# A change to a kernel

A Trainium2 kernel in raw Bass. Each change is traced through the code before it is run; then its result is given, and at the end why.

## The inputs

The reference program's inputs, by name, type and shape:

~~~text
x: float32 [50000, 128]
src: int32 [50000]
dst: int32 [50000]
edge_attr_70: float32 [50000, 70]
edge_weight: float32 [50000]
L0_gnn_W_self0: float32 [128, 128]
L0_gnn_W_neigh0: float32 [128, 128]
L0_gnn_b0: float32 [128]
L0_gnn_W_self1: float32 [128, 128]
L0_gnn_W_neigh1: float32 [128, 128]
L0_gnn_b1: float32 [128]
L1_gnn_Wf: float32 [449, 128]
L1_gnn_bf: float32 [128]
L1_gnn_Wq: float32 [128, 128]
L1_gnn_Wk: float32 [128, 128]
L1_gnn_Wa: float32 [128, 1]
L1_gnn_Wu: float32 [128, 128]
L1_gnn_bu: float32 [128]
L2_gnn_W: float32 [128, 128]
L2_gnn_b: float32 [128]
L2_gnn_bn_gamma: float32 [128]
L2_gnn_bn_beta: float32 [128]
L2_gnn_ln_gamma: float32 [128]
L2_gnn_ln_beta: float32 [128]
L3_gnn_W: float32 [3, 128, 128]
L3_gnn_b: float32 [3, 128]
~~~

## The kernel

This version passes the check below. Parts that the changes do not touch are left out, as marked.

~~~python
from contextlib import ExitStack
import concourse.bass as bass
from concourse import mybir
F32 = mybir.dt.float32
BF16 = mybir.dt.bfloat16
F16 = mybir.dt.float16
I32 = mybir.dt.int32
ALU = mybir.AluOpType
ACT = mybir.ActivationFunctionType
AX = mybir.AxisListType
P = 128
N_REAL = 50000
D = 128
TILES = 392
NP = TILES * P
STEPS = 2 * TILES
GT = 4
GROUPS = TILES // GT
RING = 7
SPARE = 16
HALF = 4
REGION = 8
# ... lines 23 to 28 stand in the diff
DEPTH = GT
AHEAD = 2
EPS = 1e-5
WARM = 16
CHUNKS = [(c * P, min(P, TILES - c * P)) for c in range((TILES + P - 1) // P)]
class Signal:
    def __init__(self, handle, base=WARM):
        self.sem, self.base = handle, base
    def at(self, n):
        return n + self.base
    def advance(self, n):
# ... lines 40 to 43 left out
    def mark(self, ins):
        ins.then_inc(self.counter.sem, 1)
        self.n += 1
        return self.counter.at(self.start + self.n)
    def wait(self, value=None):
        self.eng.wait_ge(self.counter.sem, self.counter.at(self.start + self.n) if value is None else value)
class Signals:
    def __init__(self, make):
# ... lines 52 to 66 left out
        self.out_ready = sig("out_ready")
# ... lines 68 to 71 left out
        self.part_ready = sig("part_ready")
# ... lines 73 to 77 left out
        self.k_ready = sig("k_ready")
        self.q_ready = sig("q_ready")
        self.prod_ready = sig("prod_ready")
        self.u_ready = sig("u_ready")
        self.um_ready = sig("um_ready")
        self.a_ready = sig("a_ready")
        self.g_ready = sig("g_ready")
        self.z_ready = sig("z_ready")
        self.first_add = sig("first_add")
        self.second_add = sig("second_add")
# ... lines 88 to 93 stand in the diff
    def sb(name, shape, dt=F32):
        return ctx.enter_context(nc.sbuf_tensor(name, shape, dt))
    def sig(name, base=WARM):
        return Signal(ctx.enter_context(nc.semaphore(name)), base)
    def dram(name, shape, dt=F32):
        return nc.dram_tensor(name, shape, dt, kind="Internal").ap()
    k.ps = ctx.enter_context(nc.psum_tensor("ps", [P, 8, 512], F32))
    k.ident = sb("ident", [P, P])
    k.iota = sb("iota", [P, P])
    k.w = {n: sb("w_" + n, [P, P]) for n in
# ... lines 104 to 113 left out
    k.rel = {o: sb("rel_" + o, [P, STEPS + SPT]) for o in ("dst", "src")}
    k.keep = {o: sb("keep_" + o, [P, STEPS + SPT]) for o in ("dst", "src")}
    k.weight = sb("weight_dst", [P, STEPS + SPT])
    k.idx = {o: sb("idx_" + o, [P, TILES + SLOTS], I32) for o in ("dst", "src")}
    k.edge_src = sb("edge_src", [P, TILES + SLOTS], I32)
    k.edge_dst = sb("edge_dst", [P, TILES + SLOTS], I32)
    k.ctl_slot = {o: sb("ctl_slot_" + o, [1, STEPS], I32) for o in ("dst", "src")}
    k.ctl_out = {o: sb("ctl_out_" + o, [1, 2, STEPS // 2], I32) for o in ("dst", "src")}
    k.ctl_ready = {o: sb("ctl_ready_" + o, [1, STEPS // REGION], I32) for o in ("dst", "src")}
    k.ctl_free = {o: sb("ctl_free_" + o, [1, GROUPS], I32) for o in ("dst", "src")}
    k.ctl_step = sb("ctl_step", [1, STEPS // REGION, 2, REGION], I32)
    k.ctl_need = sb("ctl_need", [1, STEPS // REGION, 5], I32)
    k.ctl_added = sb("ctl_added", [1, GROUPS], I32)
    k.ctl_last = sb("ctl_last", [1, GROUPS], I32)
# ... lines 128 to 131 left out
    k.table = [dram(f"table{n}", [NP, D]) for n in range(2)]
    k.agg = dram("agg", [NP + SPARE * P, D])
    k.agg_src = dram("agg_src", [NP + SPARE * P, ZW])
# ... lines 135 to 137 left out
    k.rec = {"dst": dram("rec_dst", [NP, 4]), "src": dram("rec_src", [NP, 2])}
# ... lines 139 to 152 left out
def constants_and_loads(k, ins):
# ... lines 154 to 170 left out
        to = k.b_row[name] if name in k.b_row else k.b[name][:, 0, :]
        loads.append((to[:, :], b.partition_broadcast(P)))
    sp_loads = loads[len(k.act_store):]
    first = k.sp_store + k.sp_dma + k.sp_second
    sp_signals = first + [k.sp_second[n % RING] for n in range(len(sp_loads) - len(first))]
    for signal in k.act_store + sp_signals:
        signal.advance(16)
    with ExitStack() as ctx:
        lane_i = ctx.enter_context(nc.sbuf_tensor("lane_i", [P, P], I32))
        diff_i = ctx.enter_context(nc.sbuf_tensor("diff_i", [P, P], I32))
# ... lines 181 to 183 left out
        def _(sp):
            for signal, (to, of) in zip(sp_signals, sp_loads):
                sp.dma_start(to, of).then_inc(signal.sem, 16)
            for signal in first:
# ... lines 188 to 195 left out
        def _(pool):
            pool.iota(lane_i[:, :], pattern=[[1, P]], base=0, channel_multiplier=0).then_inc(made, 1)
            pool.iota(diff_i[:, :], pattern=[[1, P]], base=0, channel_multiplier=-1).then_inc(made, 1)
            for n, signal in enumerate(k.pool_dma + k.pool_pair):
# ... lines 200 to 207 left out
        def _(dve):
            dve.wait_ge(made, 2)
            dve.tensor_copy(k.iota[:, :], lane_i[:, :])
            dve.tensor_scalar(k.ident[:, :], diff_i[:, :], 0.0, None, ALU.is_equal)
            dve.memset(k.eps[:, :], EPS)
            for signal in first + k.act_store:
# ... lines 214 to 219 left out
def prepare(k, ins):
    with ExitStack() as ctx:
        starts = {o: ctx.enter_context(k.nc.sbuf_tensor("starts_" + o, [P, TILES + 1], F32))
                  for o in ("src", "dst")}
        order_edges(k, ins, starts)
        for n, o in enumerate(("src", "dst")):
            plan_steps(k, n, o, starts[o])
def order_edges(k, ins, starts):
    nc, s = k.nc, k.s
    keys = ("src", "dst")
    with ExitStack() as ctx:
        def sb(name, shape, dt=F32):
            return ctx.enter_context(nc.sbuf_tensor(name, shape, dt))
        def sem(name):
# ... lines 234 to 241 stand in the diff
        ew_part = [sb(f"ew_part{n}", [P, TILES]) for n in range(3)]
        rest = [sb(f"ew_rest{n}", [P, TILES]) for n in range(2)]
        bins_i = sb("bins_i", [P, TILES + 1], I32)
        edge_i = sb("edge_i", [P, TILES], I32)
        bins = sb("bins", [P, TILES + 1], F16)
        lanes = sb("lanes", [P, P], F16)
        tri_i = sb("tri_i", [P, P], I32)
        before = sb("before", [P, P], BF16)
        from_on = sb("from_on", [P, P], BF16)
        onehot = sb("onehot_tile", [P, DEPTH, 2, TILES], BF16)
        lane_hot = sb("lane_hot", [P, DEPTH, 4, P], BF16)
        products = sb("products", [P, 2, GT, TILES], BF16)
        rec = {"dst": sb("recs_dst", [P, TILES, 4]), "src": sb("recs_src", [P, TILES, 2])}
        pos = sb("pos", [P, 2, 2, GT])
        pos_i = sb("pos_i", [P, 2, 2, GT], I32)
        pos_t = sb("pos_t", [P, 2, 2, GT], I32)
        pos_l = sb("pos_l", [P, 2, 2, GT], I32)
        place = sb("place", [P, 2, 2, GT], I32)
        staged = {"dst": sb("staged_dst", [P, 2, GT, 4]), "src": sb("staged_src", [P, 2, GT, 2])}
        iotas, loaded, prepared = sem("iotas"), sem("loaded"), sem("prepared")
        count_ps = {"src": k.ps[:, 0, 0:TILES + 1], "dst": k.ps[:, 1, 0:TILES + 1]}
        deg_ps = [k.ps[:, 2, 0:TILES], k.ps[:, 3, 0:TILES]]
        with nc.Block() as block:
            @block.sync
            def _(sp):
                sp.dma_start(k.edge_src[:, 0:TILES], ins["src"].rearrange("(p t) -> p t", p=P)).then_inc(loaded, 16)
                sp.dma_start(k.edge_dst[:, 0:TILES], ins["dst"].rearrange("(p t) -> p t", p=P)).then_inc(loaded, 16)
# ... lines 269 to 275 left out
            @block.vector
            def _(dve):
                c = Chain(k.dve_chain, dve)
                dve.wait_ge(iotas, 3)
                dve.tensor_copy(bins[:, :], bins_i[:, :])
                dve.tensor_copy(lanes[:, :], bins_i[:, 0:P])
                dve.tensor_scalar(before[:, :], tri_i[:, :], 0.0, None, ALU.is_gt)
                dve.tensor_scalar(from_on[:, :], tri_i[:, :], 0.0, None, ALU.is_le)
                dve.tensor_copy(rec["src"][:, :, 1], edge_i[:, :])
                dve.memset(rec["dst"][:, :, 3], 0.0)
                for o in keys:
# ... lines 287 to 296 stand in the diff
                c.wait()
                for o in keys:
# ... lines 299 to 305 stand in the diff
                c.wait()
                c.mark(dve.tensor_copy(part_b[:, :], rest[0][:, :]))
                c.wait()
                c.mark(dve.tensor_copy(ew_part[1][:, :], part_b[:, :]))
                c.wait()
                c.mark(dve.tensor_tensor(rest[1][:, :], rest[0][:, :], ew_part[1][:, :], ALU.subtract))
                c.wait()
                c.mark(dve.tensor_copy(part_b[:, :], rest[1][:, :]))
                c.wait()
                ins_ = c.mark(dve.tensor_copy(ew_part[2][:, :], part_b[:, :]))
# ... lines 316 to 318 left out
        tile_starts(k, keys, tile_i, bins, count_ps, starts)
        hot_ready, lane_ready, ranks_ready, weighted_ready = s.onehot_ready, s.part_ready, s.mm_done, s.w_ready
        ranked, counted = s.acc_done, s.step_done
        with nc.Block() as block:
            @block.vector
            def _(dve):
                per = 6
                def tile_hot(t, b, n, used):
                    if used:
                        dve.wait_ge(counted.sem, counted.at(t - (DEPTH - 1)))
                    dve.tensor_scalar(onehot[:, b, n, :], bins[:, 0:TILES], tile_f[keys[n]][:, bass.ds(t, 1)],
                                      None, ALU.is_equal).then_inc(hot_ready.sem, 1)
                def lanes_hot(t, b):
                    dve.tensor_scalar(lane_hot[:, b, 0, :], lanes[:, :], lane_f[:, bass.ds(t, 1)], None,
                                      ALU.is_equal).then_inc(lane_ready.sem, 1)
                def group(g, half, first):
                    c = Chain(k.dve_chain, dve, g, per)
                    for q in range(GT):
                        t = g * GT + q
                        ahead, b = t + AHEAD, (q + AHEAD) % DEPTH
                        if q == 0 and not first:
                            dve.wait_ge(k.pool_pair[half].sem, scattered(g, half))
                        for n, o in enumerate(keys):
                            dve.wait_ge(ranks_ready.sem, ranks_ready.at(t * 2 + n + 1))
                            dve.tensor_tensor_reduce(
                                products[:, n, q, :], onehot[:, q, n, :], count_ps[o][:, 0:TILES], 1.0, 0.0,
                                ALU.mult, ALU.add, pos[:, half, n, q:q + 1]).then_inc(ranked.sem, 1)
                        if q == GT - 1:
                            dve.wait_ge(ranked.sem, ranked.at((g + 1) * GT * 2))
                            c.mark(dve.tensor_copy(pos_i[:, half, :, :], pos[:, half, :, :]))
                            for o in keys:
                                c.mark(dve.tensor_copy(staged[o][:, half, :, :], rec[o][:, bass.ds(g * GT, GT), :]))
                        used = not first or q >= DEPTH - AHEAD
                        tile_hot(ahead, b, 0, used)
                        if q == GT - 1:
                            c.wait()
                            c.mark(dve.tensor_scalar(pos_t[:, half, :, :], pos_i[:, half, :, :], 7, None,
                                                     ALU.arith_shift_right))
                            c.mark(dve.tensor_scalar(pos_l[:, half, :, :], pos_i[:, half, :, :], 127, None,
                                                     ALU.bitwise_and))
# ... lines 359 to 361 left out
                    c.mark(dve.scalar_tensor_tensor(place[:, half, :, :], pos_l[:, half, :, :], float(TILES),
                                                    pos_t[:, half, :, :], ALU.mult, ALU.add))
# ... lines 364 to 372 left out
                with dve.Fori(1, GROUPS // 2) as it:
# ... lines 374 to 389 left out
            def _(act):
                with act.Fori(0, TILES // DEPTH) as it:
                    for b in range(DEPTH):
                        t = it * DEPTH + b
                        act.wait_ge(lane_ready.sem, lane_ready.at(t + 1))
                        for part in range(3):
                            act.activation(lane_hot[:, b, 1 + part, :], lane_hot[:, b, 0, :], ACT.Copy,
                                           scale=ew_part[part][:, bass.ds(t, 1)]).then_inc(weighted_ready.sem, 1)
# ... lines 398 to 401 left out
            def _(pe):
                def degrees(t, b, first):
                    for part in range(4):
# ... lines 405 to 408 left out
                        mm = pe.matmul(deg_ps[min(part, 1)], lane_hot[:, b, part, :], onehot[:, b, 1, :],
                                       start=first and part < 2, stop=True, skip_group_check=True)
                    mm.then_inc(counted.sem, 1)
                def tile(t, b, first):
                    for n, o in enumerate(keys):
                        if not (first and b == 0):
                            pe.wait_ge(ranked.sem, ranked.at(t * 2 + n - 1))
                            pe.matmul(count_ps[o][:, 0:TILES], from_on[:, :], onehot[:, (b - 1) % DEPTH, n, :],
                                      start=False, stop=True, skip_group_check=True)
                        pe.wait_ge(hot_ready.sem, hot_ready.at(t * 2 + n + 1))
                        pe.matmul(count_ps[o][:, 0:TILES], before[:, :], onehot[:, b, n, :], start=False,
                                  stop=True, skip_group_check=True).then_inc(ranks_ready.sem, 1)
                    if not (first and b == 0):
                        degrees(t - 1, (b - 1) % DEPTH, first and b == 1)
# ... lines 423 to 451 left out
def tile_starts(k, keys, tile_i, bins, count_ps, starts):
    nc, s = k.nc, k.s
    LOW = 16
    JOINT = 4
    HIGH = P // JOINT
    PARTS = 7
    cut = TILES // PARTS
    with ExitStack() as ctx:
        def sb(name, shape, dt=F32):
            return ctx.enter_context(nc.sbuf_tensor(name, shape, dt))
# ... lines 462 to 464 left out
        first_i, first = sb("first_i", [P, LOW], I32), sb("first_f", [P, LOW])
        counts = sb("counts", [P, 2, LOW])
        bins_f = sb("bins_f", [P, TILES + 1])
        after = sb("after", [P, 4, TILES + 1])
        ones = sb("ones_starts", [P, P])
        counted, tiles_made, starts_done = (ctx.enter_context(nc.semaphore(n)) for n in (
            "highs_lows_counted", "tiles_made", "starts_done"))
        with nc.Block() as block:
# ... lines 473 to 476 left out
            def _(dve):
# ... lines 478 to 503 left out
                for n in range(2):
                    dve.wait_ge(s.step_done.sem, s.step_done.at(2 * PARTS - 1 + n))
                    for block_ in range(JOINT):
                        lanes = slice(block_ * HIGH, (block_ + 1) * HIGH)
# ... lines 508 to 510 left out
                for n in range(2):
                    for l in range(LOW):
                        if n * LOW + l >= 4:
                            dve.wait_ge(s.mm_done.sem, s.mm_done.at(n * LOW + l - 3))
                        dve.tensor_scalar(after[:, l % 4, :], bins_f[:, :], first[:, l:l + 1],
                                          counts[:, n, l:l + 1], ALU.is_gt, ALU.mult
                                          ).then_inc(s.part_ready.sem, 1)
# ... lines 518 to 522 left out
            def _(pe):
                def count(part, first):
                    for n in range(2):
                        pe.wait_ge(s.onehot_ready.sem, s.onehot_ready.at(part * 2 + n + 1))
                        for m in range(0, cut, JOINT):
                            mm = pe.matmul(k.ps[:, 4 + n, 0:JOINT * LOW],
# ... lines 529 to 531 left out
                        mm.then_inc(s.step_done.sem, 1)
# ... lines 533 to 535 left out
                for n, o in enumerate(keys):
                    for l in range(LOW):
                        pe.wait_ge(s.part_ready.sem, s.part_ready.at(n * LOW + l + 1))
                        pe.matmul(count_ps[o], ones[:, :], after[:, l % 4, :], start=(l == 0), stop=True,
                                  skip_group_check=True).then_inc(s.mm_done.sem, 1)
# ... lines 541 to 544 left out
def plan_steps(k, number, o, starts):
    nc, s = k.nc, k.s
    with ExitStack() as ctx:
        def sb(name, shape, dt=F32):
            return ctx.enter_context(nc.sbuf_tensor(f"{name}_{o}", shape, dt))
        def sem(name):
            return ctx.enter_context(nc.semaphore(f"{name}_{o}"))
# ... lines 552 to 558 left out
        last = sb("last", [P, 2, 4])
# ... lines 560 to 565 left out
        ones = sb("ones_f", [P, P])
# ... lines 567 to 580 left out
        with nc.Block() as block:
            @block.sync
            def _(sp):
                sp.dma_start(recs[:, :, :], k.rec[o].rearrange("(p t) c -> p t c", p=P)).then_inc(loaded, 16)
                sp.wait_ge(last_ready, 1)
                for c in range(4):
                    sp.dma_start(k.last_step_dram[number, c * P:(c + 1) * P].rearrange("(p a) -> p a", a=1),
                                 last[:, 0, c:c + 1]).then_inc(last_out, 16)
# ... lines 589 to 730 left out
            def _(pe):
                pe.wait_ge(loaded, 16)
                for v, value in enumerate(values):
                    for n, (first, size) in enumerate(CHUNKS):
                        mm = pe.transpose(k.ps[0:size, v, n * P:(n + 1) * P], value[:, first:first + size],
                                          k.ident[:, :])
                    mm.then_inc(transposed, 1)
                pe.wait_ge(ready, 1)
                pe.wait_ge(copied, 1)
                for h in range(2):
                    cut = slice(h * half, (h + 1) * half)
                    jobs = [(2, ones, gt), (4, node_t, chosen)] + ([(6, w_t, chosen)] if o == "dst" else [])
                    for bank, lhs, rhs in jobs:
                        for n, (_, size) in enumerate(CHUNKS):
                            l = ones[0:size, :] if lhs is ones else lhs[0:size, n, :]
                            mm = pe.matmul(k.ps[:, bank + h, 0:half], l, rhs[0:size, n, cut],
                                           start=(n == 0), stop=(n == len(CHUNKS) - 1))
                mm.then_inc(summed, 1)
# ... lines 749 to 755 left out
def sum_over_nodes(k, o, table, width, out, weighted=False):
# ... lines 757 to 762 left out
    with ExitStack() as ctx:
        def sb(name, shape, dt=F32):
            return ctx.enter_context(nc.sbuf_tensor(k.name(name), shape, dt))
        ring = sb("ring", [P, SLOTS * width])
# ... lines 767 to 804 left out
        def _(dve):
# ... lines 806 to 814 left out
            with dve.Fori(0, turns) as it:
# ... lines 816 to 819 left out
                for half in range(SPT // HALF):
# ... lines 821 to 826 left out
                    for n in range(HALF):
# ... lines 828 to 831 left out
                        dve.scalar_tensor_tensor(acc[:, q, 0:cols], acc[:, (q - 1) % SPT, 0:cols],
                                                 keep[:, q:q + 1], k.ps[:, q % 8, 0:cols],
                                                 ALU.mult, ALU.add).then_inc(s.acc_done.sem, 1)
# ... lines 835 to 871 left out
        def _(act):
            def stage_columns(step, region):
# ... lines 874 to 877 left out
                act.copy(keep[:, cut], k.keep[o][:, bass.ds(step, REGION)]).then_inc(s.cols_staged.sem, 1)
# ... lines 879 to 918 left out
def fold_layers(k):
    nc = k.nc
    with ExitStack() as ctx:
        def sb(name, shape):
            return ctx.enter_context(nc.sbuf_tensor(name, shape, F32))
        turned = sb("turned", [P, 4, P])
        two = sb("w_two", [P, P])
        turns_done, turns_copied, two_done, two_copied, rows_done, rows_copied = (
            ctx.enter_context(nc.semaphore(n)) for n in
            ("turns_done", "turns_copied", "two_done", "two_copied", "rows_done", "rows_copied"))
        with nc.Block() as block:
            @block.tensor
            def _(pe):
                for n, m in enumerate((k.w["g0"], k.w["g1"], k.b_row["g0"], k.b_row["g1"])):
                    mm = pe.transpose(k.ps[:, 0, n * P:(n + 1) * P], m[:, :], k.ident[:, :])
                mm.then_inc(turns_done, 1)
# ... lines 935 to 953 left out
def graph_pass(k, table, out, out_scale, row=None, tiles=None, weighted=False):
# ... lines 955 to 957 left out
    UNROLL = 2 * RING
    LEAD = 5
    BLOCK = GT * D
# ... lines 961 to 965 left out
    with ExitStack() as ctx:
        def sb(name, shape, dt=F32):
            return ctx.enter_context(nc.sbuf_tensor(k.name(name), shape, dt))
        ring = sb("ring", [P, (SLOTS + 1) * D])
# ... lines 970 to 972 left out
        addend, total = (sb(n, [P, (RING + 1) * BLOCK]) for n in ("addend", "total")) if adds_to else (None, sums)
# ... lines 974 to 1009 left out
        def _(dve):
# ... lines 1011 to 1015 left out
            with dve.Fori(0, STEPS // HOTS) as it:
# ... lines 1017 to 1019 left out
                for region in range(2):
                    need = nc.values_load_multi_w_load_instructions(
                        k.ctl_need[0:1, bass.ds(it * 2 + region, 1), :].rearrange("a m c -> a (m c)"),
                        engines=[dve.engine], min_val=0, max_val=RING * BLOCK,
                        skip_runtime_bounds_check_because="worked out by plan_steps, waits are masked below")[1]
                    dve.wait_ge(s.tiles_ready.sem, s.tiles_ready.at(need[0] & 1023))
                    for half in range(2):
# ... lines 1027 to 1045 left out
                        dve.tensor_tensor(total[:, at], sums[:, at], addend[:, at], ALU.add).then_inc(added.sem, 1)
# ... lines 1047 to 1051 left out
        def _(pe):
            for b in range(8):
                mm = pe.matmul(k.ps[:, b, 0:D], k.ident[:, :], k.ident[:, :], start=True, stop=True,
                               skip_group_check=True)
            mm.then_inc(opened, 1)
            flat = k.ps.rearrange("p b d -> p (b d)")
            with pe.Fori(0, STEPS // HOTS) as it:
                hots = pe.snap(it * (HOTS // HALF) + s.onehot_ready.base)
                for region in range(2):
# ... lines 1061 to 1065 left out
                    for q in range(REGION):
                        if q % HALF == 0:
                            pe.wait_ge(s.onehot_ready.sem, hots + (region * 2 + q // HALF + 1))
                        pe.matmul(flat[:, bass.ds(banks[q], D)], hot[:, region * REGION + q, :],
                                  ring[:, bass.ds(slots[q], D)], start=False, stop=True,
                                  skip_group_check=True).then_inc(s.step_done.sem, 1)
        @block.scalar
        def _(act):
# ... lines 1074 to 1078 left out
            def begin(lap, n):
                r = n % RING
                act.wait_ge(k.sp_dma[r].sem, k.sp_dma[r].at((lap * 2 + n // RING + 1) * (16 * loads)))
                first = (n % 2) * GT
                act.copy(k.ps[:, first:first + GT, 0:D], seed[:, r]).then_inc(seeded.sem, 1)
            def end(lap, n):
                full = act.value_load(k.ctl_last[0:1, bass.ds(lap * UNROLL + n, 1)], min_val=0, max_val=STEPS)
                act.wait_ge(s.step_done.sem, s.step_done.at(full))
# ... lines 1087 to 1098 left out
            def turn(lap, n, more):
                end(lap, n)
                if more > 1:
                    begin(lap, n + 2)
                if more and row is not None:
                    constants(lap, n + 1)
            with act.Fori(0, laps - 1) as lap:
                for n in range(UNROLL):
                    turn(lap, n, 2)
            for n in range(UNROLL):
                turn(laps - 1, n, UNROLL - 1 - n)
        @block.sync
        def _(sp):
            def load(lap, n):
# ... lines 1113 to 1116 left out
                sp.dma_start(seed[:, r], rows(table, at, GT)).then_inc(k.sp_dma[r].sem, 16)
                if tiles is not None:
                    sp.dma_start(block_of(addend, r), rows(tiles, at, GT)).then_inc(k.sp_dma[r].sem, 16)
            def store(lap, n):
                r = n % RING
                if adds_to:
                    turns = sp.value_load(k.ctl_added[0:1, bass.ds(lap * UNROLL + n, 1)], min_val=1, max_val=STEPS)
# ... lines 1124 to 1127 left out
                sp.dma_start(rows(out, (lap * UNROLL + n) * GT, GT), block_of(total, r)
# ... lines 1129 to 1131 left out
            with sp.Fori(0, laps - 1) as lap:
# ... lines 1133 to 1153 left out
class Turn:
    def __init__(self, loop, g, r, it, n):
        self.loop, self.g, self.r, self.it, self.n = loop, g, r, it, n
    @property
    def b(self):
        return self.r % 2
    @property
    def done(self):
        return self.loop.count(self.n + 1)
    @property
    def prior(self):
        return self.loop.count(self.n)
    @property
    def free(self):
        return self.loop.count(self.n if self.r == 0 else self.n - 1)
    @property
    def slot_before(self):
        return self.loop.count(self.n + 1 - RING)
    def landed(self, dmas):
        return self.loop.rounds(self.loop.k.sp_dma[self.r].base, dmas, (self.n - self.r) // RING + 1)
    def gathered(self, dmas):
        return self.loop.rounds(self.loop.k.pool_dma[self.r].base, dmas, (self.n - self.r) // RING + 1)
    def rounds_of(self, signals, dmas):
        return self.loop.rounds(signals[self.r].base, dmas, (self.n - self.r) // RING)
    def stored(self, dmas):
        return self.loop.rounds(self.loop.k.pool_dma[self.r].base, dmas, (self.n - self.r) // RING)
class Round:
    def __init__(self, k, eng, it):
        self.k, self.eng, self.it, self.known = k, eng, it, {}
    def value(self, key, make):
        if isinstance(self.it, int):
            return make()
        if key not in self.known:
            self.known[key] = self.eng.snap(make())
        return self.known[key]
    def count(self, n):
        first = self.value("first", lambda: self.it * RING + self.k.top)
        return first if n == 0 else self.value(n, lambda: first + n)
    def rounds(self, base, dmas, more):
        return self.value((base, dmas, more), lambda: (self.it + more) * (16 * dmas) + base)
def by_groups(k, eng, *parts):
    def turn(loop, r, ends):
        for lag, part in parts:
            n = r - lag
            if not ends or 0 <= loop.it * RING + n < GROUPS:
                part(Turn(loop, loop.it * RING + n, n % RING, loop.it + n // RING, n))
    first = Round(k, eng, 0)
    for r in range(RING):
        turn(first, r, True)
    with eng.Fori(1, GROUPS // RING) as it:
        loop = Round(k, eng, it)
        for r in range(RING):
            turn(loop, r, False)
    end = Round(k, eng, GROUPS // RING)
    for r in range(max(lag for lag, _ in parts)):
        turn(end, r, True)
def node_pass(k, loads, stores, engines, tallies, used_up=()):
    nc, s = k.nc, k.s
    counted = k.s.all + [signal for pair in k.norm_signals for signal in pair]
    k.top = max(signal.base for signal in counted)
    with nc.Block() as block:
        @block.sync
        def _(sp):
            def body(t):
                for signal in used_up:
                    sp.wait_ge(signal.sem, t.slot_before)
                if not used_up:
                    sp.wait_ge(k.pool_dma[t.r].sem, t.stored(len(stores)))
# ... lines 1222 to 1228 stand in the diff
        def _(pool):
            level(k, pool, counted)
            def body(t):
                pool.wait_ge(s.out_ready.sem, t.done)
                pool.sem_inc(k.pool_pass, 1)
                for buf, table in stores:
                    pool.dma_start(rows(table, t.g * GT, GT), buf[:, t.r]).then_inc(k.pool_dma[t.r].sem, 16)
            if "gpsimd" in engines:
                by_groups(k, pool, (0, lambda t: engines["gpsimd"](pool, t)), (4, body))
            else:
# ... lines 1239 to 1250 left out
class Norm:
    def __init__(self, k, ctx, number=0):
        self.k = k
        self.bn, self.stat, self.root_sig, self.inverse, self.scaled, self.factor = (x[number] for x in k.norm_signals)
        def sb(name, shape):
            return ctx.enter_context(k.nc.sbuf_tensor(k.name(name), shape, F32))
# ... lines 1257 to 1279 left out
    def scale_by(self, dve, t, extra):
        dve.wait_ge(self.inverse.sem, t.done)
        dve.tensor_tensor(self.scale[:, t.r, :], self.scale[:, t.r, :], extra, ALU.mult
                          ).then_inc(self.scaled.sem, 1)
    def row_shift(self, dve, t, scaled):
        dve.wait_ge((self.scaled if scaled else self.inverse).sem, t.done)
        dve.scalar_tensor_tensor(self.shift[:, t.r, :], self.mv[:, t.r, :, 0], -1.0, self.scale[:, t.r, :],
                                 ALU.mult, ALU.mult).then_inc(self.factor.sem, 1)
# ... lines 1288 to 1301 left out
def ring_buffer(k, ctx, name, width=D):
    return ctx.enter_context(k.nc.sbuf_tensor(k.name(name), [P, RING, GT, width], F32))
def pair_buffer(k, ctx, name):
    return ctx.enter_context(k.nc.sbuf_tensor(k.name(name), [P, 2, GT, D], F32))
def bank(k, n):
    return k.ps[:, n, :].rearrange("p (t d) -> p t d", t=GT)
def norm_pass(k, x, out):
    s = k.s
    with ExitStack() as ctx:
# ... lines 1311 to 1318 left out
        def scalar(act):
            def apply(t):
                act.wait_ge(k.pool_dma[t.r].sem, t.stored(1))
                norm.apply(act, t, hb, xb, ACT.Relu).then_inc(s.out_ready.sem, 1)
            by_groups(k, act, (1, lambda t: norm.square_root(act, t)), (3, apply))
        node_pass(k, [(xb, x)], [(hb, out)], {"vector": vector, "scalar": scalar},
                  [(s.out_ready, 1)] + norm.tallies(), (s.out_ready,))
def sage_pass(k, h, w_self, w_neigh, bias, out, x=None, x_out=None):
    s = k.s
    with ExitStack() as ctx:
        hb, ab = ring_buffer(k, ctx, "h"), ring_buffer(k, ctx, "agg")
# ... lines 1330 to 1334 left out
        loads = [(hb, h), (ab, k.agg)] + ([(xb, x)] if x is not None else [])
# ... lines 1336 to 1338 left out
        def scalar(act):
            def means(t):
# ... lines 1341 to 1343 left out
                for q in range(GT):
                    ins = act.activation(mean[:, b, q, :], ab[:, t.r, q, :], ACT.Copy,
                                         scale=k.mean_scale[:, bass.ds(t.g * GT + q, 1)])
                ins.then_inc(s.part_ready.sem, 1)
# ... lines 1348 to 1352 left out
            def relu(t):
                act.wait_ge(s.mm_read.sem, t.done)
                act.activation(ob[:, t.r], yb[:, t.r], ACT.Relu).then_inc(s.out_ready.sem, 1)
            def normed(t):
                norm.apply(act, t, ob, yb, ACT.Relu).then_inc(s.out_ready.sem, 1)
# ... lines 1358 to 1361 left out
        def tensor(pe):
            def turn(t):
                b = t.b
                landed(pe, t)
                pe.wait_ge(s.in_copied.sem, t.free)
                for q in range(GT):
                    mm = pe.transpose(bank(k, b)[:, q, :], hb[:, t.r, q, :], k.ident[:, :])
                mm.then_inc(s.in_t.sem, 1)
                pe.wait_ge(s.part_ready.sem, t.done)
                pe.wait_ge(s.h_copied.sem, t.free)
                for q in range(GT):
                    mm = pe.transpose(bank(k, 2 + b)[:, q, :], mean[:, b, q, :], k.ident[:, :])
                mm.then_inc(s.h_t.sem, 1)
            def multiply(t):
# ... lines 1376 to 1379 left out
                for q in range(GT):
                    pe.matmul(bank(k, 4 + b)[:, q, :], h_t[:, b, q, :], w_self[:, :], start=True, stop=False)
                    mm = pe.matmul(bank(k, 4 + b)[:, q, :], a_t[:, b, q, :], w_neigh[:, :],
                                   start=False, stop=True)
                mm.then_inc(s.mm_done.sem, 1)
# ... lines 1385 to 1408 left out
        node_pass(k, loads, stores, {"vector": vector, "scalar": scalar, "tensor": tensor},
                  [(s.out_ready, 1), (s.h_t, 1), (s.part_ready, 1), (s.in_t, 1),
                   (s.mm_done, 1), (s.in_copied, 1), (s.h_copied, 1), (s.mm_read, 1)]
                  + (norm.tallies() + [(s.x_ready, 1)] if x is not None else []),
                  (s.in_t, s.part_ready) + ((s.x_ready,) if x is not None else ()))
def attention_pass(k, h, x, x_out, out):
    s = k.s
    with ExitStack() as ctx:
        hb, ab = ring_buffer(k, ctx, "h"), ring_buffer(k, ctx, "agg", ZW)
# ... lines 1418 to 1421 left out
        loads = [(hb, h), (ab, k.agg_src, ZW), (xb, x)]
        def landed(eng, t):
            eng.wait_ge(k.sp_dma[t.r].sem, t.landed(len(loads)))
        def scalar(act):
            def first(t):
# ... lines 1427 to 1432 left out
            def stored(t):
                act.wait_ge(s.mm2_done.sem, t.done)
                act.copy(ob[:, t.r], bank(k, 6 + t.b)).then_inc(s.out_ready.sem, 1)
            by_groups(k, act, (2, lambda t: norm.square_root(act, t)), (0, first), (6, stored), (3, normed))
        def tensor(pe):
            def turn(t):
                b = t.b
                landed(pe, t)
                pe.wait_ge(s.in_copied.sem, t.free)
                for q in range(GT):
                    mm = pe.transpose(bank(k, b)[:, q, :], hb[:, t.r, q, :], k.ident[:, :])
                mm.then_inc(s.in_t.sem, 1)
            def multiply(t):
# ... lines 1446 to 1448 left out
                for q in range(GT):
                    mm = pe.matmul(bank(k, 4 + b)[:, q, :], h_t[:, b, q, :], k.w["u"][:, :],
                                   start=True, stop=True)
                mm.then_inc(s.mm_done.sem, 1)
            def turn_normed(t):
# ... lines 1454 to 1456 left out
                for q in range(GT):
                    mm = pe.transpose(bank(k, 2 + b)[:, q, :], nb[:, t.r, q, :], k.ident[:, :])
                mm.then_inc(s.h_t.sem, 1)
            def multiply_normed(t):
                b = t.b
                pe.wait_ge(s.h_copied.sem, t.done)
                pe.wait_ge(s.out_ready.sem, t.free)
                for q in range(GT):
                    mm = pe.matmul(bank(k, 6 + b)[:, q, :], n_t[:, b, q, :], k.w["gcn"][:, :],
                                   start=True, stop=True)
                mm.then_inc(s.mm2_done.sem, 1)
            by_groups(k, pe, (1, multiply), (4, turn_normed), (0, turn), (5, multiply_normed))
        def vector(dve):
            def weigh(t):
                landed(dve, t)
                for q in range(GT):
                    ins = dve.scalar_tensor_tensor(xb[:, t.r, q, :], ab[:, t.r, q, 0:D], ab[:, t.r, q, D + 1:D + 2],
                                                   xb[:, t.r, q, :], ALU.mult, ALU.add)
# ... lines 1475 to 1480 left out
            def total(t):
                dve.wait_ge(s.mm_read.sem, t.done)
                dve.wait_ge(s.second_add.sem, t.done)
                dve.tensor_tensor(yb[:, t.r], yb[:, t.r], xb[:, t.r], ALU.add).then_inc(s.x_ready.sem, 1)
# ... lines 1485 to 1487 left out
            def scale(t):
                norm.scale_by(dve, t, k.dinv_w[:, bass.ds(t.g * GT, GT)])
# ... lines 1490 to 1494 left out
            by_groups(k, dve, (3, lambda t: norm.inverse_root(dve, t)), (1, bias), (3, scale), (0, weigh),
                      (3, lambda t: norm.row_shift(dve, t, True)), (1, total), (4, copy), (1, moments),
                      (1, lambda t: norm.mean_variance(dve, t)))
        node_pass(k, loads, [(ob, out), (yb, x_out)], {"vector": vector, "scalar": scalar, "tensor": tensor},
                  [(s.out_ready, 1), (s.h_t, 1), (s.in_t, 1), (s.mm_done, 1), (s.in_copied, 1),
                   (s.h_copied, 1), (s.mm_read, 1), (s.x_ready, 1), (s.h_ready, 1),
                   (s.mm2_done, 1), (s.second_add, 1)] + norm.tallies(extra=True), (s.h_t, s.x_ready))
def elu_pass(k, x, out):
    s, nc = k.s, k.nc
    with ExitStack() as ctx:
        ab, tb = ring_buffer(k, ctx, "x"), ring_buffer(k, ctx, "y")
        eb, qb = ring_buffer(k, ctx, "exp"), ring_buffer(k, ctx, "square")
        ones = ctx.enter_context(nc.sbuf_tensor("ones_col", [P, 1], F32))
        ones_ready = ctx.enter_context(nc.semaphore("ones_col_ready"))
        def vector(dve):
            dve.memset(ones[:, :], 1.0).then_inc(ones_ready, 1)
# ... lines 1511 to 1513 left out
            def less_one(t):
                dve.wait_ge(s.exp_ready.sem, t.done)
                dve.tensor_scalar(eb[:, t.r], eb[:, t.r], 1.0, -1.0, ALU.min, ALU.add).then_inc(s.second_add.sem, 1)
            def larger(t):
                dve.wait_ge(s.second_add.sem, t.done)
                dve.tensor_tensor(eb[:, t.r], eb[:, t.r], tb[:, t.r], ALU.max).then_inc(s.h_ready.sem, 1)
            by_groups(k, dve, (2, less_one), (0, biased), (2, larger))
        def scalar(act):
            def exponential(t):
                act.wait_ge(s.x_ready.sem, t.done)
                act.wait_ge(k.pool_dma[t.r].sem, t.stored(1))
                act.activation(eb[:, t.r], tb[:, t.r], ACT.Exp).then_inc(s.exp_ready.sem, 1)
            def square(t):
                act.wait_ge(s.h_ready.sem, t.done)
                act.activation(qb[:, t.r], eb[:, t.r], ACT.Square).then_inc(s.part_ready.sem, 1)
# ... lines 1529 to 1559 stand in the diff
                   (s.h_ready, 1), (s.part_ready, 1)], (s.h_ready,))
def batch_factors(k):
    nc = k.nc
    with ExitStack() as ctx:
        def sb(name, shape):
            return ctx.enter_context(nc.sbuf_tensor(name, shape, F32))
        means, sq = sb("bn_means", [1, 2, D]), sb("bn_sq", [1, D])
        factor = sb("bn_factor", [1, 2, D])
        ones = sb("ones_row", [1, P])
        var_ready, root_ready, rows_ready, spread = (ctx.enter_context(nc.semaphore(n)) for n in (
            "var_ready", "root_ready_bn", "rows_ready", "spread"))
        with nc.Block() as block:
            @block.vector
            def _(dve):
                c = Chain(k.dve_chain, dve)
                dve.memset(ones[:, :], 1.0)
# ... lines 1576 to 1579 left out
                c.mark(dve.tensor_scalar(means[:, :, :], means[:, :, :], 1.0 / N_REAL, None, ALU.mult))
                c.wait()
                c.mark(dve.tensor_tensor(sq[:, :], means[:, 0, :], means[:, 0, :], ALU.mult))
# ... lines 1583 to 1589 left out
                c.mark(dve.tensor_tensor(factor[:, 0, :], sq[:, :], k.bn_rows[:, 0, :], ALU.mult))
                c.wait()
                c.mark(dve.tensor_tensor(sq[:, :], means[:, 0, :], factor[:, 0, :], ALU.mult))
# ... lines 1593 to 1596 left out
                for n, name in enumerate(("bn_a", "bn_b")):
# ... lines 1598 to 1605 left out
            def _(pe):
                pe.wait_ge(rows_ready, 1)
                pe.matmul(k.ps[:, 2, 0:2 * D], ones[:, :], factor[:, :, :].rearrange("p n d -> p (n d)"),
                          start=True, stop=True).then_inc(spread, 1)
def batch_pass(k, o, x, x_out, out):
# ... lines 1611 to 1614 left out
    with ExitStack() as ctx:
        eb, xb, yb, ob, zb, tb = (ring_buffer(k, ctx, n) for n in ("o", "x", "y", "out", "z", "table"))
# ... lines 1617 to 1621 left out
        def _(sp):
            def load(t):
# ... lines 1624 to 1626 left out
                for buf, of in ((eb, o), (xb, x)):
                    sp.dma_start(buf[:, t.r], rows(of, t.g * GT, GT)).then_inc(k.sp_dma[t.r].sem, 16)
            by_groups(k, sp, (0, load))
        @block.gpsimd
        def _(pool):
            level(k, pool, counted)
            def enter(t):
                pool.wait_ge(k.sp_dma[t.r].sem, t.landed(2))
                pool.sem_inc(k.pool_pass, 1)
                pool.tensor_tensor(eb[:, t.r], eb[:, t.r], k.b["bn_a"][:, :, :], ALU.mult).then_inc(s.first_add.sem, 1)
# ... lines 1637 to 1642 left out
            def store(t):
                pool.wait_ge(s.out_ready.sem, t.done)
                pool.wait_ge(s.z_ready.sem, t.done)
                pool.sem_inc(k.pool_pass, 1)
                for buf, to in stores:
                    pool.dma_start(rows(to, t.g * GT, GT), buf[:, t.r]).then_inc(k.pool_dma[t.r].sem, 16)
# ... lines 1649 to 1652 left out
        def _(dve):
            def shift(t):
                dve.wait_ge(s.first_add.sem, t.done)
                dve.tensor_tensor(eb[:, t.r], eb[:, t.r], k.b["bn_b"][:, :, :], ALU.add).then_inc(s.second_add.sem, 1)
            def inner_moments(t):
                dve.wait_ge(s.second_add.sem, t.done)
                inner.moments(dve, eb, t)
            def gamma(t):
                dve.wait_ge(s.h_ready.sem, t.done)
                dve.tensor_tensor(yb[:, t.r], yb[:, t.r], k.b["ln_g"][:, :, :], ALU.mult).then_inc(s.f_ready.sem, 1)
# ... lines 1663 to 1669 left out
            by_groups(k, dve, (2, gamma), (1, lambda t: inner.inverse_root(dve, t)),
                      (3, lambda t: outer.inverse_root(dve, t)), (0, shift),
                      (1, lambda t: inner.row_shift(dve, t, False)),
                      (3, lambda t: outer.scale_by(dve, t, k.dinv_c[:, bass.ds(t.g * GT, GT)])),
# ... lines 1674 to 1677 left out
        def _(pe):
            def turn(t):
                pe.wait_ge(s.q_ready.sem, t.done)
                pe.wait_ge(s.in_copied.sem, t.free)
                for q in range(GT):
                    mm = pe.transpose(bank(k, t.b)[:, q, :], ob[:, t.r, q, :], k.ident[:, :])
                mm.then_inc(s.in_t.sem, 1)
            def multiply(t):
                pe.wait_ge(s.in_copied.sem, t.done)
                pe.wait_ge(s.out_ready.sem, t.free)
                for q in range(GT):
                    mm = pe.matmul(bank(k, 4 + t.b)[:, q, :], o_t[:, t.b, q, :], k.g_all[:, :],
                                   start=True, stop=True)
                mm.then_inc(s.mm_done.sem, 1)
            by_groups(k, pe, (5, multiply), (4, turn))
        @block.scalar
        def _(act):
            def inner_norm(t):
                act.wait_ge(s.q_ready.sem, t.slot_before)
                act.wait_ge(s.z_ready.sem, t.slot_before)
                inner.apply(act, t, yb, eb, ACT.Identity).then_inc(s.h_ready.sem, 1)
# ... lines 1699 to 1705 left out
            def product(t):
                act.wait_ge(s.mm_done.sem, t.done)
                act.wait_ge(k.pool_dma[t.r].sem, t.stored(2))
                act.copy(tb[:, t.r], bank(k, 4 + t.b)).then_inc(s.out_ready.sem, 1)
# ... lines 1710 to 1719 left out
def edge_pass(k, h, ins):
# ... lines 1721 to 1727 left out
    with ExitStack() as ctx:
        def sb(name, shape, dt=F32):
            return ctx.enter_context(nc.sbuf_tensor(name, shape, dt))
# ... lines 1731 to 1739 left out
        B_NI, B_NJ, B_EA, B_PRE, B_Q, B_K, B_U, B_G = range(8)
        ps = k.ps
        with nc.Block() as block:
# ... lines 1743 to 1770 left out
            def _(sp):
                def load(t):
                    sp.wait_ge(k.sp_second[t.r].sem, t.rounds_of(k.sp_second, 1))
                    sp.sem_inc(k.sp_pass, 1)
                    sp.dma_start(ea[:, t.r], ea_in[:, bass.ds(t.g * GT, GT), :]).then_inc(k.sp_dma[t.r].sem, 16)
# ... lines 1776 to 1784 left out
            def _(pe):
                def turn(t):
                    pe.wait_ge(k.pool_dma[t.r].sem, t.gathered(2 * GT))
                    pe.wait_ge(k.sp_dma[t.r].sem, t.landed(1))
                    pe.wait_ge(s.in_copied.sem, t.prior)
                    pe.wait_ge(s.nj_copied.sem, t.prior)
                    pe.wait_ge(s.ea_copied.sem, t.prior)
                    for q in range(GT):
                        cut = slice(q * P, (q + 1) * P)
                        pe.transpose(ps[:, B_NI, cut], ni[:, t.r, cut], k.ident[:, :])
                        pe.transpose(ps[:, B_NJ, cut], nj[:, t.r, cut], k.ident[:, :])
                        mm = pe.transpose(ps[0:EF, B_EA, cut], ea[:, t.r, q, 0:EF], k.ident[:, :])
                    mm.then_inc(s.in_t.sem, 1)
# ... lines 1798 to 1814 left out
                def score(t):
                    pe.wait_ge(s.prod_ready.sem, t.done)
                    pe.wait_ge(s.um_ready.sem, t.prior)
                    for q in range(GT):
                        mm = pe.matmul(ps[:, B_U, q:q + 1], prod[:, t.b, q * P:(q + 1) * P], k.wa[:, :],
                                       start=True, stop=True)
                    mm.then_inc(s.u_ready.sem, 1)
                    pe.wait_ge(s.z_ready.sem, t.prior)
                    for q in range(GT):
                        cut = slice(q * P, (q + 1) * P)
                        mm = pe.matmul(ps[:, B_G, cut], f_t[:, t.r, cut], k.w["u"][:, :], start=True, stop=True)
                    mm.then_inc(s.g_ready.sem, 1)
# ... lines 1827 to 1951 left out
~~~

## The check

Each version is built for the chip and then run in the instruction-level simulator with its race detector on. The run must end, and the outputs must be finite and agree with the reference within bounds. A version can fail by a data race, a semaphore race, a deadlock, NaN or inf, wrong values, a read of memory that it has not written, or a refusal by the build. The simulator fills memory that was never written with NaN and refuses most reads of bytes that still belong to an earlier tile.

## Change 1, to the kernel above

~~~diff
--- before.py
+++ after.py
@@ -23,6 +23,7 @@
 SPT = 16
 SLOTS = RING * GT
 LANDING = 2
+REAL_GROUPS = (N_REAL - (P - 1) * TILES) // GT
 EA = 70
 EF = 65
 ZW = 130
@@ -88,6 +89,8 @@
 class Program:
     pass
 def rows(ap, first, tiles):
+    return ap.rearrange("(p t) d -> p t d", p=P)[:, bass.ds(first, tiles), :]
+def tile_rows(ap, first, tiles):
     return ap[bass.ds(first * P, tiles * P), :].rearrange("(t p) d -> p t d", p=P)
 def setup(k, ctx):
     nc = k.nc
@@ -234,8 +237,9 @@
             return ctx.enter_context(nc.semaphore(name))
         node_i = {"src": k.edge_src, "dst": k.edge_dst}
         tile_i = {o: sb(f"tile_i_{o}", [P, TILES], I32) for o in keys}
+        lane_of = {o: sb(f"lane_of_{o}", [P, TILES], I32) for o in keys}
+        place_of = {o: sb(f"place_of_{o}", [P, TILES], I32) for o in keys}
         tile_f = {o: sb(f"tile_f_{o}", [P, TILES + AHEAD]) for o in keys}
-        lane_i = sb("lane_dst_i", [P, TILES], I32)
         lane_f = sb("lane_dst_f", [P, TILES + AHEAD])
         ew = sb("ew", [P, TILES])
         part_b = sb("part_b", [P, TILES], BF16)
@@ -287,10 +291,25 @@
                     dve.memset(node_i[o][:, TILES:], 0)
                 dve.wait_ge(loaded, 48)
                 for o in keys:
-                    dve.tensor_scalar(tile_i[o][:, :], node_i[o][:, 0:TILES], 7, None, ALU.arith_shift_right)
-                dve.tensor_scalar(lane_i[:, :], node_i["dst"][:, 0:TILES], 127, None, ALU.bitwise_and)
-                dve.tensor_copy(rec["src"][:, :, 0], node_i["src"][:, 0:TILES])
-                dve.tensor_copy(rec["dst"][:, :, 0], node_i["dst"][:, 0:TILES])
+                    c.mark(dve.tensor_scalar(lane_of[o][:, :], node_i[o][:, 0:TILES], 3, None, ALU.arith_shift_right))
+                c.wait()
+                for o in keys:
+                    c.mark(dve.tensor_scalar(lane_of[o][:, :], lane_of[o][:, :], float(-(-131072 // (TILES // 8))), None,
+                                             ALU.mult))
+                c.wait()
+                for o in keys:
+                    c.mark(dve.tensor_scalar(lane_of[o][:, :], lane_of[o][:, :], 17, None, ALU.arith_shift_right))
+                c.wait()
+                for o in keys:
+                    c.mark(dve.scalar_tensor_tensor(tile_i[o][:, :], lane_of[o][:, :], -float(TILES),
+                                                    node_i[o][:, 0:TILES], ALU.mult, ALU.add))
+                c.wait()
+                for o in keys:
+                    c.mark(dve.scalar_tensor_tensor(place_of[o][:, :], tile_i[o][:, :], float(P), lane_of[o][:, :],
+                                                    ALU.mult, ALU.add))
+                c.wait()
+                for o in keys:
+                    dve.tensor_copy(rec[o][:, :, 0], place_of[o][:, :])
                 dve.tensor_copy(rec["dst"][:, :, 1], node_i["src"][:, 0:TILES])
                 c.mark(dve.tensor_copy(rec["dst"][:, :, 2], ew[:, :]))
                 c.mark(dve.tensor_copy(part_b[:, :], ew[:, :]))
@@ -299,7 +318,7 @@
                     dve.memset(tile_f[o][:, TILES:], -1.0)
                     dve.tensor_copy(tile_f[o][:, 0:TILES], tile_i[o][:, :])
                 dve.memset(lane_f[:, TILES:], -1.0)
-                dve.tensor_copy(lane_f[:, 0:TILES], lane_i[:, :])
+                dve.tensor_copy(lane_f[:, 0:TILES], lane_of["dst"][:, :])
                 c.mark(dve.tensor_copy(ew_part[0][:, :], part_b[:, :]))
                 c.wait()
                 c.mark(dve.tensor_tensor(rest[0][:, :], ew[:, :], ew_part[0][:, :], ALU.subtract))
@@ -1222,7 +1241,8 @@
                 sp.sem_inc(k.sp_pass, 1)
                 for buf, table, *cols in loads:
                     c = cols[0] if cols else D
-                    sp.dma_start(buf[:, t.r, :, 0:c], rows(table, t.g * GT, GT)[:, :, 0:c]
+                    by = tile_rows if table in (k.agg, k.agg_src) else rows
+                    sp.dma_start(buf[:, t.r, :, 0:c], by(table, t.g * GT, GT)[:, :, 0:c]
                                  ).then_inc(k.sp_dma[t.r].sem, 16)
             by_groups(k, sp, (0, body))
         @block.gpsimd
@@ -1529,31 +1549,26 @@
             by_groups(k, act, (1, exponential), (3, square))
         def tensor(pe):
             pe.wait_ge(ones_ready, 1)
-            def total(t):
+            def total(t, lanes):
                 pe.wait_ge(s.part_ready.sem, t.done)
                 first = isinstance(t.g, int) and t.g == 0
                 for n, buf in enumerate((eb, qb)):
-                    mm = pe.matmul(k.ps[0:1, n, :], ones[:, :], buf[:, t.r].rearrange("p t d -> p (t d)"),
+                    mm = pe.matmul(k.ps[0:1, n, :], ones[0:lanes, :], buf[0:lanes, t.r].rearrange("p t d -> p (t d)"),
                                    start=first, stop=True, skip_group_check=True)
                 mm.then_inc(s.out_ready.sem, 1)
-            def tail(t):
-                pe.wait_ge(s.part_ready.sem, t.done)
-                for n, buf in enumerate((eb, qb)):
-                    for q in range(GT):
-                        real = min(P, N_REAL - (t.g * GT + q) * P)
-                        if real > 0:
-                            mm = pe.matmul(k.ps[0:1, n, q * P:(q + 1) * P], ones[0:real, :], buf[0:real, t.r, q, :],
-                                           start=False, stop=True, skip_group_check=True)
-                mm.then_inc(s.out_ready.sem, 1)
-            for r in range(RING):
-                total(Turn(Round(k, pe, 0), r, r, 0, r))
-            with pe.Fori(1, GROUPS // RING - 1) as it:
+            full, short = REAL_GROUPS // RING, -(-REAL_GROUPS // RING)
+            def turn(it, lanes):
                 loop = Round(k, pe, it)
                 for r in range(RING):
-                    total(Turn(loop, it * RING + r, r, it, r))
-            for r in range(RING):
-                last = Turn(Round(k, pe, GROUPS // RING - 1), GROUPS - RING + r, r, GROUPS // RING - 1, r)
-                (tail if r == RING - 1 else total)(last)
+                    t = Turn(loop, it * RING + r, r, it, r)
+                    total(t, lanes if lanes else P if t.g < REAL_GROUPS else P - 1)
+            turn(0, P)
+            with pe.Fori(1, full) as it:
+                turn(it, P)
+            for it in range(full, short):
+                turn(it, None)
+            with pe.Fori(short, GROUPS // RING) as it:
+                turn(it, P - 1)
         node_pass(k, [(ab, x)], [(eb, out)],
                   {"vector": vector, "scalar": scalar, "tensor": tensor},
                   [(s.out_ready, 1), (s.second_add, 1), (s.x_ready, 1), (s.exp_ready, 1),
~~~

### Trace

1. Hunks in order.
 - `REAL_GROUPS = (N_REAL - (P - 1) * TILES) // GT` is added.
 - `rows` becomes the `(p t) d` view; the old form is kept as `tile_rows`.
 - `order_edges` drops `lane_i` and gains `lane_of` and `place_of`, int32 [P, 392] for each key.
 - The vector block derives lane, tile and place through marked operations, and `rec[o][:, :, 0]` takes the place.
 - `lane_f` reads `lane_of["dst"]`.
 - `node_pass` loads pick `tile_rows` for `k.agg` and `k.agg_src`, else `rows`.
 - `elu_pass` replaces `tail` with a lane count per group: PSUM banks 0 and 1, `part_ready`, `out_ready`.

2. The new map. `rows` puts table row p\*392 + t at partition p, tile t, so a node should have lane node // 392 and tile node % 392. NP = 50176 = 128\*392, so an NP-row table divides evenly and the largest row is 127\*392 + 391 = 50175. A group's view is [128, 4, 128], and the buffer `[:, t.r]` has the same shape. Partitions come from dim 0, and each run is 4\*128 contiguous floats. DRAM bounds close here.

3. Is the division exact? TILES // 8 = 49, and `-(-131072 // 49)` is 2675. With m = node >> 3, the largest real m is 6249, and 6249\*2675 = 16716075. The Trainium skill's VectorE page says integer operands are converted to fp32 and are exact only below 2^24 = 16777216. The product is below that. Even padded node 50175 gives 6271\*2675 = 16774925, still below.
 - 2675\*49 = 131075, an excess of 3, so the floor is right while 3m < 131072. Here 3\*6271 = 18813.
 - Samples: node 391 gives m = 48, product 128400, lane 0. Node 392 gives m = 49, product 131075, lane 1. Node 49999 gives 16716075 >> 17 = 127.
 - Since 392 = 8\*49, (node >> 3) // 49 equals node // 392. The arithmetic closes.

4. Tile and place. `scalar_tensor_tensor(tile_i, lane_of, -392.0, node_i)` gives node - 392\*lane: 49999 - 49784 = 215. Place is tile\*128 + lane, at most 391\*128 + 127 = 50175. All are exact in fp32. The same int32 instruction form with a float immediate already appears for `place[:, half]`. The shift immediates 3 and 17 are integers, as 7 is elsewhere.

5. Does each dependent DVE operation wait? The skill's VectorE page warns that a same-engine read-after-write is not safe without a semaphore. Both keys' shifts are marked, then `c.wait()`; multiply, `c.wait()`; shift by 17, `c.wait()`; tile, `c.wait()`; place, `c.wait()`; then the copies into `rec`. `Chain.wait` uses start + n, which counts every mark so far. The first shift follows `dve.wait_ge(loaded, 48)`. The in-place operations use identical input and output patterns, not a partial overlap. `tile_i` and `lane_of` feed `tile_f` and `lane_f` after further waits. Ten marks are added before later phases use `k.dve_chain`. How the chain's base advances afterwards is in left-out lines; `mark` itself counts, and the other printed chains have different lengths, so no printed constant is contradicted.

6. Who consumes place and node? `rec[o][..., 0]` is the place, so tile = place >> 7 agrees with `tile_i`, by which the ranks are counted. `rec["dst"][..., 1]` stays the raw source node, a gather index into a table in natural row order. `k.edge_src` and `k.edge_dst` are not rewritten, so edge gathers from such a table also remain right. Degrees come from `lane_hot` × `onehot`, giving [lane, tile], and `dinv_w` and `mean_scale` are indexed by partition and `t.g * GT + q`, matching `rows`. The detailed use of `recs` in `plan_steps` is left out.

7. Does the aggregate layout mix? `k.agg` has NP + 16\*128 rows, 408 tiles, so the new `rows` would spread it wrongly. The printed loads `(ab, k.agg)` and `(ab, k.agg_src, ZW)` pass those very objects, and `in` finds them by identity, hence `tile_rows`. Its offset is first\*128 with 512 rows: partition = place % 128, tile = place // 128, as the places require. The store of `sum_over_nodes` is left out. `graph_pass` uses `rows` for `table`, `tiles` and `out` alike; its seed tile must share [lane, tile] with PSUM rows, which the new view gives. The callers that name `tiles` are not printed.

8. Padding in `elu_pass`. Nodes 50000 to 50175 lie on lane 127, tiles 216 to 391. REAL_GROUPS = 216 // 4 = 54 exactly, so no group is mixed. `full` = 7, `short` = 8.
 - `turn(0, P)`: groups 0 to 6; only group 0 has `start=True`, once in each bank.
 - `Fori(1, 7)`: groups 7 to 48, 128 lanes.
 - `turn(7, None)`: groups 49 to 53 use 128, groups 54 and 55 use 127. `it` is an int, so `t.g < REAL_GROUPS` is a Python test.
 - `Fori(8, 14)`: groups 56 to 97 use 127.
 Every group 0 to 97 appears once, with 98 `out_ready` increments as before. For a loop variable, `lanes` is nonzero, so the comparison is not evaluated.

9. Is `ones[0:127]` against `buf[0:127]` legal? Both start at partition 0 with contraction 127, and the output is `ps[0:1, n, :]`, 512 fp32, one bank. The skill's PSUM page says writes without `first_mm` add where the bit is set; group 0 sets every column of both banks. The removed `tail` carried the same `part_ready` wait, now in `total`. Its increment also remains. Waits read k.top + 7\*7 + n + 1 for `it` = 7, the same count that a loop would give.

10. Space and races. Net growth in `order_edges` is 4\*1568 - 1568 = 4704 bytes per partition; the printed buffers of that scope are far below a full partition, though the total cannot be formed. Store groups touch disjoint t ranges of each partition block, so two groups share no bytes, and the waits for slot reuse are unchanged. The printed calls read and write a table with one view throughout.

11. Forecast. The riskiest new access is the aggregate load, closed by `tile_rows if table in (k.agg, k.agg_src)`; the fragile arithmetic is closed by 16774925 < 2^24. The residual doubt is left-out users of the old node order. No fault follows from the printed lines, so a pass is expected.

Verdict before the run: it passes the check (chance of passing: 83 in 100).

### Result

The version passed the check. It also gave the right result on a Trainium2 chip.

## Why change 1 passed

A near version failed with a data race:

~~~text
RaceCondition: Single-core race (core 0)
WRITE(rec_src) without proper synchronization with prior op WRITE(rec_src) that updates pool_pair0 to 32, but this WRITE only waited on pool_pair0 >= 16. Both are SDMA packets (numbered per (queue, engine) ring, over the whole run, in the order their producers registered them): prior is packet #9 on SWDGE queue 0 (qPoolDynamic) engine 1; current is packets on SWDGE queue 0 (qPoolDynamic) engines 2,8,10 (#10 on engine 0): one is a single packet on engine 1 and the other is sprayed over several engines, of which that one is not known to move, alone, the bytes both touch, so no ring position is c [cut]
[cut]
~~~

From that version to this one:

~~~diff
--- before.py
+++ after.py
@@ -295,9 +295,9 @@
                 c.wait()
                 for o in keys:
-                    c.mark(dve.tensor_scalar(lane_of[o][:, :], lane_of[o][:, :], float(-(-65536 // (TILES // 8))), None,
+                    c.mark(dve.tensor_scalar(lane_of[o][:, :], lane_of[o][:, :], float(-(-131072 // (TILES // 8))), None,
                                              ALU.mult))
                 c.wait()
                 for o in keys:
-                    c.mark(dve.tensor_scalar(lane_of[o][:, :], lane_of[o][:, :], 16, None, ALU.arith_shift_right))
+                    c.mark(dve.tensor_scalar(lane_of[o][:, :], lane_of[o][:, :], 17, None, ALU.arith_shift_right))
                 c.wait()
                 for o in keys:
~~~

The change most easily breaks at the integer division that turns a node into a lane. The line `float(-(-131072 // (TILES // 8)))` with a shift of 17 gives 2675. Since 2675\*49 = 131075, the excess is 3, and the floor is right while 3m < 131072, where m = node >> 3. The largest padded m is 6271, giving 18813. Its product 16774925 stays below 2^24, the VectorE page's limit for exact integers.

The near version used 65536 and 16, so 1338. There 1338\*49 = 65562, an excess of 26, and the floor fails once the remainder is 48 and 26m ≥ 65536. At m = 2547 the product is 3407886, above 52\*65536 = 3407872, so nodes 20376 to 20383 get lane 52 instead of 51. Their tile becomes -8 to -1, which matches no bin in `onehot`. The `products` sum for such an edge is then 0, so its `pos` is 0.

The printed `place` of such an edge is then 0, and if the scatter uses it as index, these edges go to row 0 of `rec_src`. The message reports two unordered writes of `rec_src` on `pool_pair0`. That they meet on this row is likely; the scatter is left out. The deciding rule is arithmetic in the code: exact lanes keep `pos` distinct, so the scatters need no order between them.

The trace in hindsight. The forecast was right. Step 3 decided it: the excess of 3, the bound 3m < 131072 and 16774925 < 2^24 all recount. The near version broke the excess bound alone, since 26m passes 65536, while its products stay far below 2^24. Step 5 rested on left-out lines for how the chain base advances, step 6 for the use of `recs`, and step 7 for the store of `sum_over_nodes` and the callers naming `tiles`. The pass settles these doubts for the simulator, and the separate chip run gave the right result.

To carry over. When a division by a constant becomes a multiply and shift, compute the multiplier's excess, test it at the largest input with the worst remainder, and check the product against 2^24; where the quotient feeds scatter ranks, one wrong floor can make two writes meet.
